# A change to a kernel

A Trainium2 kernel in Tile for eight cores. Each change is traced through the code before it is run; then its result is given, and at the end why.

## The inputs

From the reference program:

~~~python
kernel_name = 'mk_seq_preln_d1_jaxref_r8_f9361c'
~~~

The reference program's inputs, by name, type and shape, before any split over the cores:

~~~text
L0_attn_hidden_states: bfloat16 [4, 512, 512]
L0_attn_q_weight: bfloat16 [512, 512]
L0_attn_q_scale: bfloat16 [512]
L0_attn_k_weight: bfloat16 [128, 512]
L0_attn_k_scale: bfloat16 [128]
L0_attn_v_weight: bfloat16 [128, 512]
L0_attn_v_scale: bfloat16 [128]
L0_attn_o_weight: bfloat16 [512, 512]
L0_attn_o_scale: bfloat16 [512]
L0_ffn_w1: bfloat16 [1792, 512]
L0_ffn_mean_w1: bfloat16 [1792, 512]
L0_ffn_w2: bfloat16 [512, 1792]
L0_ffn_mean_w2: bfloat16 [512, 1792]
L0_ffn_w3: bfloat16 [1792, 512]
L0_ffn_mean_w3: bfloat16 [1792, 512]
~~~

## The kernel

This version passes the check below.

~~~python
from contextlib import ExitStack
import concourse.bass as bass
from concourse import masks, mybir
AX = ("core_a", "core_b", "hbm")
G8 = [list(range(8))]
F32 = mybir.dt.float32
BF = mybir.dt.bfloat16
F16 = mybir.dt.float16
ALU = mybir.AluOpType
ACT = mybir.ActivationFunctionType
X = mybir.AxisListType.X
HID = 512
INTER = 1792
SHI = INTER // 8
MSC = 256.0
TB = 2.0**50
TS = 2.0**50
def input_shard_spec():
    return {
        "L0_attn_hidden_states": (("core_a", "core_b"), None, None),
        "L0_attn_o_weight": (AX, None),
        "L0_attn_o_scale": (AX,),
        "L0_ffn_w1": (AX, None),
        "L0_ffn_mean_w1": (AX, None),
        "L0_ffn_w3": (AX, None),
        "L0_ffn_mean_w3": (AX, None),
        "L0_ffn_w2": (AX, None),
        "L0_ffn_mean_w2": (AX, None),
    }
def kernel(tc, ins, outs):
    nc = tc.nc
    out = outs[0]
    A = {k.replace("L0_attn_", "").replace("L0_ffn_", "f_"): v for k, v in ins.items()}
    ENG = mybir.EngineType
    with ExitStack() as es:
        const = es.enter_context(tc.sbuf_pool(name="const", bufs=1))
        wk2 = es.enter_context(tc.sbuf_pool(name="wk2", bufs=2))
        wkp = es.enter_context(tc.sbuf_pool(name="wkp", bufs=20))
        psx = es.enter_context(tc.psum_pool(name="psx", bufs=3))
        pmm = es.enter_context(tc.psum_pool(name="pmm", bufs=3))
        psm = es.enter_context(tc.psum_pool(name="psm", bufs=1))
        pss = es.enter_context(tc.psum_pool(name="pss", bufs=1))
        es.enter_context(tc.manual_schedule(engines={ENG.PE, ENG.Activation, ENG.DVE, ENG.Pool, ENG.SP}))
        x = A["hidden_states"]
        x_all = const.tile([128, 4, HID], BF, name="x_all")
        wn = const.tile([128, 6, HID], BF, name="wn")
        xv = x[0].rearrange("(t p) f -> p t f", p=128)
        qv = A["q_weight"][:, :].rearrange("(t p) f -> p t f", p=128)
        scb = const.tile([128, 8], BF, name="scb")
        nc.sync.dma_start(out=x_all[:, 0:2, :], in_=xv[:, 0:2, :])
        nc.scalar.dma_start(out=wn[:, 4, :], in_=A["k_weight"][:, :])
        nc.sync.dma_start(out=x_all[:, 2:4, :], in_=xv[:, 2:4, :])
        nc.sync.dma_start(out=wn[:, 0:2, :], in_=qv[:, 0:2, :])
        nc.scalar.dma_start(out=scb[:, 4:5], in_=A["k_scale"][:].rearrange("(p o) -> p o", o=1))
        nc.sync.dma_start(out=scb[:, 0:4], in_=A["q_scale"][:].rearrange("(t p) -> p t", p=128))
        nc.sync.dma_start(out=wn[:, 2:4, :], in_=qv[:, 2:4, :])
        fw = const.tile([112, 2, 2, HID], BF, name="fw")
        fm = const.tile([112, 2, 2, HID], BF, name="fm")
        for w, nm in ((0, "1"), (1, "3")):
            nc.sync.dma_start(out=fw[:, w, :, :], in_=A["f_w" + nm][:, :].rearrange("(c p) f -> p c f", p=112))
            nc.sync.dma_start(out=fm[:, w, :, :], in_=A["f_mean_w" + nm][:, :].rearrange("(c p) f -> p c f", p=112))
        fw2 = const.tile([128, 896], BF, name="fw2")
        fm2 = const.tile([128, 896], BF, name="fm2")
        nc.sync.dma_start(out=fw2[:], in_=A["f_w2"][:, :].rearrange("h (two f) -> (h two) f", two=2))
        nc.sync.dma_start(out=fm2[:], in_=A["f_mean_w2"][:, :].rearrange("h (two f) -> (h two) f", two=2))
        nc.sync.dma_start(out=wn[:, 5, :], in_=A["v_weight"][:, :])
        nc.sync.dma_start(out=scb[:, 5:6], in_=A["v_scale"][:].rearrange("(p o) -> p o", o=1))
        wo = const.tile([64, HID], BF, name="wo")
        nc.sync.dma_start(out=wo[:], in_=A["o_weight"][:, :])
        nc.sync.dma_start(out=scb[:64, 6:7], in_=A["o_scale"][:].rearrange("(p o) -> p o", o=1))
        wz = const.tile([128, 512], BF, name="wz")
        nc.vector.memset(wz[:].bitcast(F32), 0.0)
        half = const.tile([128, 1], F32, name="half")
        nc.vector.memset(half[:], -0.5)
        selq = const.tile([128, 2, 4, 4, 32], F16, name="selq")
        nc.vector.memset(selq[:].rearrange("p t r j s -> p (t r j s)").bitcast(F32), 0.0)
        selk = const.tile([128, 8, 32], F16, name="selk")
        nc.vector.memset(selk[:].rearrange("p g s -> p (g s)").bitcast(F32), 0.0)
        mpads = []
        for i in range(4):
            mp = const.tile([128, 4, 128], BF, name=f"mpad{i}")
            nc.vector.memset(mp[:].rearrange("p r s -> p (r s)").bitcast(F32), 0.0)
            mpads.append(mp)
        pid = nc.vector.partition_id()
        dume = const.tile([128, 1], F32, name="dume")
        nc.scalar.activation(out=dume[:], in_=half[:], func=ACT.Exp)
        id16 = const.tile([128, 128], F16, name="id16")
        masks.make_identity(nc, id16[:])
        WqT = const.tile([128, 2, 4, 4, 4, 32], F16, name="WqT")
        WkT = const.tile([128, 4, 8, 32], F16, name="WkT")
        nc.gpsimd.memset(WkT[:].rearrange("p k g s -> p (k g) s")[:, :, 16:32].bitcast(F32), 0.0)
        nc.gpsimd.memset(WqT[:].rearrange("p a k r j s -> p (a k r j) s")[:, :, 16:32].bitcast(F32), 0.0)
        idb = const.tile([128, 128], BF, name="idb")
        nc.vector.tensor_copy(out=idb[:], in_=id16[:])
        kb = const.tile([128, 1], F32, name="kb")
        idr = id16[:].rearrange("p (j s) -> p j s", s=32)
        nc.vector.tensor_reduce(out=kb[:], in_=idr[:, :, 16:17], axis=mybir.AxisListType.XY, op=ALU.add)
        nc.vector.tensor_scalar(out=kb[:], in0=kb[:], scalar1=MSC, scalar2=None, op0=ALU.mult)
        nc.vector.tensor_copy(out=selk[:, :, 0:16], in_=id16[:].rearrange("p (g s) -> p g s", s=16))
        for tp in range(2):
            for jl in range(2):
                nc.vector.tensor_copy(out=selq[:, tp, :, 2 * tp + jl, 0:16],
                                      in_=id16[:, jl * 64:(jl + 1) * 64].rearrange("p (r s) -> p r s", s=16))
        for i in range(6):
            wps = psx.tile([128, 512], F32, name="wps", tag="ex")
            nc.tensor.matmul(wps[:], lhsT=wz[:, 0:128], rhs=wz[:], start=True, stop=True)
        xnT = const.tile([128, 4, 512], F16, name="xnT")
        asum = const.tile([128, 8], F32, name="asum")
        cs = const.tile([128, 8], F32, name="cs")
        ch = const.tile([128, 8], F16, name="ch")
        WvT = const.tile([128, 4, 128], F16, name="WvT")
        def stats(xt, nm):
            st = wk2.tile([128, 6], F32, name="st" + nm)
            nc.vector.bn_stats(out=st[:], in_=xt)
            return st
        def rstd2(sts, nm):
            n = len(sts)
            mv = wk2.tile([128, n, 2], F32, name="mv" + nm)
            for i, st in enumerate(sts):
                nc.vector.bn_aggr(out=mv[:, i, :], in_=st[:])
            ve = wk2.tile([128, n], F32, name="ve" + nm)
            nc.vector.tensor_scalar(out=ve[:], in0=mv[:, :, 1], scalar1=1e-5, scalar2=None, op0=ALU.add)
            rs = wk2.tile([128, n], F32, name="rs" + nm)
            nc.gpsimd.tensor_tensor(out=rs[:], in0=ve[:], in1=half[:].to_broadcast([128, n]), op=ALU.pow)
            return mv, rs
        def wabs(t):
            src, n = (wn[:, t, :], 128) if t < 6 else (wo[:], 64)
            junk = wk2.tile([128, HID], BF, name="junk")
            nc.scalar.activation(out=junk[:n], in_=src, func=ACT.Abs, accum_out=asum[:n, t:t + 1])
        def wscale(lo, hi, n=128):
            nc.vector.scalar_tensor_tensor(out=cs[:n, lo:hi], in0=asum[:n, lo:hi], scalar=HID * 1e-8,
                                           in1=scb[:n, lo:hi], op0=ALU.max, op1=ALU.mult)
        idp = idb[:].rearrange("p (j r s) -> p r j s", j=2, r=4)
        def wtrans(t):
            if t == 4:
                tp = psx.tile([128, 4, 128], BF, name="wtp", tag="ex")
                for k in range(4):
                    nc.tensor.transpose(tp[:, k, :], wn[:, t, k * 128:(k + 1) * 128], idb[:])
                nc.scalar.activation(out=WkT[:].rearrange("p k g s -> p (k g) s")[:, :, 0:16],
                                     in_=tp[:].rearrange("p k (e s) -> p (k e) s", s=16), func=ACT.Sign)
            else:
                tp = psx.tile([128, 4, 4, 2, 16], F32, name="wtq", tag="ex")
                for k in range(4):
                    nc.tensor.matmul(tp[:, k], lhsT=wn[:, t, k * 128:(k + 1) * 128], rhs=idp, start=True, stop=True)
                j0 = 2 * (t % 2)
                nc.scalar.activation(out=WqT[:, t // 2].rearrange("p k r j s -> p (k r) j s")[:, :, j0:j0 + 2, 0:16],
                                     in_=tp[:].rearrange("p k r j s -> p (k r) j s"), func=ACT.Sign)
        sgs, Ds = {}, {}
        def wsat(t, dt):
            n = 128 if t < 6 else 64
            sg = const.tile([128, HID], dt, name=f"sg{t}")
            nc.gpsimd.tensor_scalar(out=sg[:n], in0=(wn[:, t, :] if t < 6 else wo[:]), scalar1=TS, scalar2=TS,
                                    op0=ALU.mult, op1=ALU.mult)
            sgs[t] = sg
        def wsg(t):
            n = 128 if t < 6 else 64
            nc.vector.tensor_scalar(out=sgs[t][:n], in0=sgs[t][:n], scalar1=1.0, scalar2=-1.0, op0=ALU.min, op1=ALU.max)
        def wD(t, dt):
            n = 128 if t < 6 else 64
            wscale(t, t + 1, n)
            D = const.tile([128, 128], dt, name=f"D{t}")
            idt = idb if dt == BF else id16
            nc.vector.tensor_scalar(out=D[:n, :n], in0=idt[:n, :n], scalar1=cs[:n, t:t + 1], scalar2=1.0 / HID,
                                    op0=ALU.mult, op1=ALU.mult)
            Ds[t] = D
        def wT(t, dst):
            n = 128 if t < 6 else 64
            tp = psm.tile([128, 4, n], F32, name=f"dtp{t}", tag="mx")
            for k in range(4):
                nc.tensor.matmul(tp[:, k, :], lhsT=sgs[t][:n, k * 128:(k + 1) * 128], rhs=Ds[t][:n, :n], start=True,
                                 stop=True)
            nc.scalar.copy(out=dst[:], in_=tp[:])
        cqk = const.tile([128, 2, 4], F32, name="cqk")
        ckp = const.tile([128, 2], F32, name="ckp")
        def kscale():
            wscale(4, 5)
            nc.vector.tensor_scalar(out=ch[:, 4:5], in0=cs[:, 4:5], scalar1=1.0 / HID, scalar2=None, op0=ALU.mult)
            ps = psm.tile([128, 2], F32, name="ckps", tag="mx")
            for a in range(2):
                nc.tensor.matmul(ps[:, a:a + 1], lhsT=selk[:, 4 * a:4 * a + 4, :].rearrange("p g s -> p (g s)"),
                                 rhs=ch[:, 4:5], start=True, stop=True)
            nc.vector.tensor_copy(out=ckp[:], in_=ps[:])
        def qsc_a(a):
            wscale(2 * a, 2 * a + 2)
            nc.vector.tensor_scalar(out=ch[:, 2 * a:2 * a + 2], in0=cs[:, 2 * a:2 * a + 2], scalar1=1.0 / HID, scalar2=None,
                                    op0=ALU.mult)
        def qsc_b(a):
            ps = psm.tile([128, 4], F32, name="cqps", tag="mx")
            for r in range(4):
                for tp in range(2):
                    nc.tensor.matmul(ps[:, r:r + 1], lhsT=selq[:, tp, r].rearrange("p j s -> p (j s)"),
                                     rhs=ch[:, 2 * a + tp:2 * a + tp + 1], start=tp == 0, stop=tp == 1)
            nc.vector.tensor_scalar(out=cqk[:, a, :], in0=ps[:], scalar1=0.25, scalar2=ckp[:, a:a + 1],
                                    op0=ALU.mult, op1=ALU.mult)
        def xnorm(t, mv, rs, i):
            xn = const.tile([128, HID], F16, name=f"xn{t}")
            nc.vector.tensor_scalar(out=xn[:], in0=x_all[:, t, :], scalar1=mv[:, i, 0:1], scalar2=rs[:, i:i + 1],
                                    op0=ALU.subtract, op1=ALU.mult)
            return xn
        def xtrans(t, xn):
            tp = pmm.tile([128, 4, 128], F16, name="tp", tag="mm")
            for k in range(4):
                nc.tensor.transpose(tp[:, k, :], xn[:, k * 128:(k + 1) * 128], id16[:])
            return tp
        def xevac(t, tp, act):
            dst = xnT[:, :, t * 128:(t + 1) * 128]
            if act:
                nc.scalar.copy(out=dst, in_=tp[:])
            else:
                nc.vector.tensor_copy(out=dst, in_=tp[:])
        KT = const.tile([128, 2, 512], F16, name="KT")
        KTm = const.tile([128, 2, 4, 512], F16, name="KTm")
        for a in range(2):
            nc.gpsimd.memset(KTm[:, a].rearrange("p j k -> p (j k)").bitcast(F32), 0.0)
        JO = (2, 3, 0, 1)
        def kproj(a, h, pool, tag):
            ps = pool.tile([128, 256], F32, name="kps", tag=tag)
            c = slice(h * 256, (h + 1) * 256)
            for k in range(4):
                nc.tensor.matmul(ps[:], lhsT=WkT[:, k, 4 * a:4 * a + 4, :].rearrange("p j s -> p (j s)"),
                                 rhs=xnT[:, k, c], start=k == 0, stop=k == 3)
            return ps
        KT = const.tile([128, 2, 512], F16, name="KT")
        def kevac(a, h, ps, act):
            o = KT[:, a, h * 256:(h + 1) * 256]
            if act:
                nc.scalar.activation(out=o, in_=ps[:], func=ACT.Identity, bias=kb[:])
            else:
                nc.vector.tensor_scalar(out=o, in0=ps[:], scalar1=kb[:], scalar2=None, op0=ALU.add)
        def kmask(a):
            for j in JO:
                g = slice(32 * j, 32 * j + 32)
                nc.gpsimd.tensor_copy(out=KTm[g, a, j, :], in_=KT[g, a, :])
        QT = const.tile([128, 2, 4, 256], F16, name="QT")
        xo = const.tile([128, 4, 256], F16, name="xo")
        def qproj(a, r, pool, tag):
            ps = pool.tile([128, 256], F32, name="qps", tag=tag)
            for k in range(4):
                nc.tensor.matmul(ps[:], lhsT=WqT[:, a, k, r].rearrange("p j s -> p (j s)"), rhs=xo[:, k, :],
                                 start=k == 0, stop=k == 3)
            nc.scalar.activation(out=QT[:, a, r, :], in_=ps[:], func=ACT.Copy, scale=cqk[:, a, r:r + 1])
        V = const.tile([128, 4, 8, 17], BF, name="V")
        vps = {}
        def vproj(pool, tag, ts):
            if ts[0] == 0:
                vpt = pool.tile([128, 4, 128], F32, name="vps", tag=tag)
                vps[0] = vpt
            ps = vps[0]
            for t in ts:
                for k in range(4):
                    nc.tensor.matmul(ps[:, t, :], lhsT=xnT[:, k, t * 128:(t + 1) * 128], rhs=WvT[:, k, :],
                                     start=k == 0, stop=k == 3)
            if ts[-1] == 3:
                nc.scalar.copy(out=V[:, :, :, 0:16], in_=ps[:].rearrange("p t (g d) -> p t g d", d=16))
        def warm(n):
            for i in range(n):
                wps = psm.tile([128, 512], F32, name="wps2", tag="mx")
                nc.tensor.matmul(wps[:], lhsT=wz[:, 0:128], rhs=wz[:], start=True, stop=True)
        wabs(4)
        wtrans(4)
        warm(2)
        s0 = stats(x_all[:, 0, :], "a")
        s1 = stats(x_all[:, 1, :], "b")
        mv0, rs0 = rstd2([s0, s1], "a")
        s2 = stats(x_all[:, 2, :], "c")
        s3 = stats(x_all[:, 3, :], "d")
        mv1, rs1 = rstd2([s2, s3], "b")
        wtrans(0)
        warm(2)
        wabs(0)
        wabs(1)
        kscale()
        xn0 = xnorm(0, mv0, rs0, 0)
        xn1 = xnorm(1, mv0, rs0, 1)
        tp0 = xtrans(0, xn0)
        tp1 = xtrans(1, xn1)
        xevac(0, tp0, True)
        xevac(1, tp1, True)
        xn2 = xnorm(2, mv1, rs1, 0)
        xn3 = xnorm(3, mv1, rs1, 1)
        wtrans(1)
        tp2 = xtrans(2, xn2)
        tp3 = xtrans(3, xn3)
        xevac(2, tp2, False)
        xevac(3, tp3, False)
        k0 = kproj(0, 0, psm, "mx")
        nc.vector.tensor_copy(out=xo[:], in_=xnT[:, :, bass.ds((pid % 2) * 256, 256)])
        qsc_a(0)
        k1 = kproj(0, 1, psx, "ex")
        kevac(0, 0, k0, True)
        kevac(0, 1, k1, False)
        qsc_b(0)
        wabs(5)
        qproj(0, 0, pmm, "mm")
        W13 = const.tile([128, 8, INTER], BF, name="W13")
        W2 = const.tile([128, 8, 14, 64], BF, name="W2")
        Wo = const.tile([128, 8, 4, 64], BF, name="Wo")
        sW13 = const.tile([128, 8, SHI], BF, name="sW13")
        sW2 = const.tile([128, 14, 64], BF, name="sW2")
        sWo = const.tile([128, 4, 64], BF, name="sWo")
        every = const.tile([128, 8, 8], F32, name="every")
        d = const.tile([112, 2, 2, HID], BF, name="d")
        d2 = const.tile([128, 896], BF, name="d2")
        co = const.tile([128, 4], F32, name="co")
        sd = const.tile([112, 2, 2, HID], BF, name="sd")
        sd2 = const.tile([128, 896], BF, name="sd2")
        nco = const.tile([128, 4], F32, name="nco")
        flat = lambda ap: ap.rearrange("p c f -> p (c f)")
        ones = const.tile([128, 128], F32, name="ones")
        nc.gpsimd.memset(ones[:], 1.0)
        part = const.tile([128, 8], F32, name="part")
        nc.gpsimd.memset(part[:], 0.0)
        nc.gpsimd.memset(V[:, :, :, 16:17], 1.0)
        def fp_d(w):
            a, b, o, t = (fw[:, w], fm[:, w], d[:, w], sd[:, w]) if w < 2 else (fw2[:], fm2[:], d2[:], sd2[:])
            nc.gpsimd.tensor_tensor(out=o, in0=a, in1=b, op=ALU.subtract)
            nc.gpsimd.tensor_scalar(out=t, in0=o, scalar1=TB, scalar2=TB, op0=ALU.mult, op1=ALU.mult)
        fp_d(0)
        kmask(0)
        wsat(5, BF)
        wsat(6, BF)
        fp_d(1)
        fp_d(2)
        pidg = nc.gpsimd.partition_id()
        x_own = const.tile([128, 2, HID], BF, name="x_own")
        def xown():
            nc.gpsimd.tensor_copy(out=x_own[:], in_=x_all[:, bass.ds((pidg % 2) * 2, 2), :])
        def fp_abs(w, h):
            n, m = (112, 512) if w < 2 else (128, 448)
            src = (flat(d[:, w]) if w < 2 else d2[:])[:, h * m:(h + 1) * m]
            jf = wk2.tile([128, 512], BF, name="junkf")
            nc.scalar.activation(out=jf[:n, :m], in_=src, func=ACT.Abs, accum_out=part[:n, 4 * h + w:4 * h + w + 1])
        def fp_x():
            with tc.collective(replica_groups=G8, shared_outs=[every[:]], sems=1) as cc:
                (s0,) = cc.sems
                inc = cc.remote_dma_broadcast_einops(every[:], part[:], remote_sem=s0, repeat="R p f -> S p R f")
                cc.wait_inc(s0, inc, acquire=[every[:]])
        tot = const.tile([128, 4], F32, name="tot")
        def fp_tot():
            nc.vector.tensor_reduce(out=tot[:], in_=every[:].rearrange("p r (h f) -> p f r h", h=2), axis=mybir.AxisListType.XY, op=ALU.add)
        def fp_coef():
            cps = psm.tile([128, 4], F32, name="cps", tag="mx")
            nc.tensor.matmul(cps[:], lhsT=ones[:], rhs=tot[:], start=True, stop=True)
            nc.vector.tensor_scalar(out=co[:], in0=cps[:], scalar1=1.0 / (HID * INTER), scalar2=None, op0=ALU.mult)
            nc.vector.tensor_scalar(out=nco[:], in0=co[:], scalar1=-1.0, scalar2=None, op0=ALU.mult)
        def fp_mix(w):
            n = 112 if w < 2 else 128
            t, b = (flat(sd[:, w]), flat(fm[:, w])) if w < 2 else (sd2[:], fm2[:])
            nc.vector.tensor_scalar(out=t, in0=t, scalar1=co[:n, w:w + 1], scalar2=nco[:n, w:w + 1], op0=ALU.min,
                                    op1=ALU.max)
            nc.gpsimd.tensor_tensor(out=t, in0=t, in1=b, op=ALU.add)
        def fp_w(w, b):
            tp = psm.tile([128, 2, SHI], BF, name="ftp", tag="mx")
            for kl in range(2):
                k = 2 * b + kl
                for c in range(2):
                    nc.tensor.transpose(tp[:, kl, c * 112:(c + 1) * 112], sd[:, w, c, k * 128:(k + 1) * 128],
                                        idb[:112, :112])
            nc.scalar.copy(out=sW13[:, w * 4 + 2 * b:w * 4 + 2 * b + 2, :], in_=tp[:])
        def fp_w2(lo, hi):
            tp = psm.tile([128, hi - lo, 128], BF, name="ftp2", tag="mx")
            for c in range(lo, hi):
                nc.tensor.transpose(tp[:, c - lo, :], sd2[:, c * 128:(c + 1) * 128], idb[:])
            nc.scalar.activation(out=sW2[:].rearrange("p (two c) h -> p two c h", two=2)[:, :, lo:hi, :],
                                 in_=tp[:].rearrange("p c (h two) -> p two c h", two=2), func=ACT.Copy, scale=0.5)
        def fp_gather():
            with tc.collective(replica_groups=G8, shared_outs=[W13[:], W2[:], Wo[:]], sems=3) as cc:
                s0, s1, s2 = cc.sems
                i2 = cc.remote_dma_broadcast_einops(Wo[:].rearrange("p r k h -> p r (k h)"),
                                                    sWo[:].rearrange("p k h -> p (k h)"), remote_sem=s2,
                                                    repeat="R p f -> S p R f")
                i0 = cc.remote_dma_broadcast_einops(W13[:], sW13[:], remote_sem=s0, repeat="R p k i -> S p k (R i)")
                i1 = cc.remote_dma_broadcast_einops(W2[:].rearrange("p r t h -> p r (t h)"),
                                                    sW2[:].rearrange("p t h -> p (t h)"), remote_sem=s1,
                                                    repeat="R p f -> S p R f")
                cc.wait_inc(s2, i2, acquire=[Wo[:]])
                cc.wait_inc(s0, i0, acquire=[W13[:]])
                cc.wait_inc(s1, i1, acquire=[W2[:]])
        shr = pss.tile([128, 512], F32, name="shr")
        Q2 = {}
        units = [(0, 0), (0, 1), (1, 0), (1, 1)]
        MROW = (0, 1, 2, 3)
        MHALF = ()
        EFULL = ()
        def M(step, jl):
            qt, a = units[step // 8]
            i = step % 4
            r = (step % 8) // 4 * 2 + i // 2
            jp = 1 - i % 2
            mp = mpads[qt * 2 + a]
            j = jp + 2 * jl
            ps = pmm.tile([128, 512], F32, name="mps", tag="mm")
            if step in MROW:
                g = slice(32 * j, 32 * j + 16)
            elif step in MHALF:
                g = slice(64 * jl, 64 * jl + 64)
            else:
                g = slice(0, 128)
            rhs = KT[g, a, :] if step in MROW else KTm[g, a, j, :]
            nc.tensor.matmul(ps[:], lhsT=QT[g, a, r, qt * 128:(qt + 1) * 128], rhs=rhs, start=True, stop=True)
            nc.vector.tensor_reduce(out=mp[:, r, 32 * j + 16:32 * j + 17], in_=ps[:], axis=X, op=ALU.max, negate=True)
        def T(hu):
            qt, a = units[hu // 2]
            rh = hu % 2
            mp = mpads[qt * 2 + a]
            mst = shr[:, 256:384].bitcast(BF).rearrange("p (r q) -> p r q", r=2)
            for rl in range(2):
                nc.tensor.transpose(mst[:, rl, :], mp[:, 2 * rh + rl, :], idb[:])
            q2 = wk2.tile([128, 2, 128], F16, name="q2")
            nc.vector.scalar_tensor_tensor(out=q2[:], in0=mst, scalar=1.0 / MSC,
                                           in1=QT[:, a, 2 * rh:2 * rh + 2, qt * 128:(qt + 1) * 128], op0=ALU.mult,
                                           op1=ALU.add)
            Q2[hu] = q2
        attn, PT, PVt = {}, {}, {}
        SP = {}
        def E_mm(e, jl, ktls):
            hu = e // 4
            a = units[hu // 2][1]
            j = e % 2 + 2 * jl
            if ktls[0] == 0:
                sps = psx.tile([128, 2, 256], F32, name="sps", tag="ex")
                SP[e, jl] = sps
            for ktl in ktls:
                kt = e % 4 // 2 * 2 + ktl
                g = slice(0, 128) if e in EFULL else slice(64 * jl, 64 * jl + 64)
                nc.tensor.matmul(SP[e, jl][:, ktl, :], lhsT=KTm[g, a, j, kt * 128:(kt + 1) * 128], rhs=Q2[hu][g],
                                 start=True, stop=True)
        def E_act(e, jl):
            p = wkp.tile([128, 2, 2, 128], BF, name="p")
            nc.scalar.activation(out=p[:].rearrange("p k r q -> p k (r q)"), in_=SP[e, jl][:], func=ACT.Exp)
            PT[e // 4, e % 2 + 2 * jl, e % 4 // 2] = p
        def ME(st):
            e = st - LAG
            m, x = st < 32, 0 <= e < 32
            pair = st in MHALF or st in MROW
            if m:
                M(st, 0)
            if m and pair:
                M(st, 1)
            if x and e in EFULL:
                E_mm(e, 0, (0, 1))
                E_act(e, 0)
            elif x:
                for ktl in range(2):
                    for jl in range(2):
                        E_mm(e, jl, (ktl,))
                for jl in range(2):
                    E_act(e, jl)
            if m and not pair:
                M(st, 1)
            if x and e in EFULL:
                E_mm(e, 1, (0, 1))
                E_act(e, 1)
        def PV(hu, j):
            a = units[hu // 2][1]
            pv = PVt[hu] = shr[:, 0:136].rearrange("p (m d) -> p m d", d=17)
            for rl in range(2):
                for kt in range(4):
                    nc.tensor.matmul(pv[:, j * 2 + rl, :], lhsT=PT[hu, j, kt // 2][:, kt % 2, rl, :],
                                     rhs=V[:, kt, 4 * a + j, :], start=kt == 0, stop=kt == 3)
        def norm(hu):
            qt, a = units[hu // 2]
            rh = hu % 2
            if qt not in attn:
                atn = wk2.tile([128, HID], BF, name="attn")
                attn[qt] = atn
            at, pv = attn[qt], PVt[hu]
            rec = wk2.tile([128, 8, 1], F32, name="rec")
            nc.vector.reciprocal(out=rec[:], in_=pv[:, :, 16:17])
            ov = at[:, a * 256:a * 256 + 256].rearrange("p (j r d) -> p j r d", r=4, d=16)[:, :, 2 * rh:2 * rh + 2, :]
            nc.vector.tensor_tensor(out=ov, in0=pv[:, :, 0:16].rearrange("p (j r) d -> p j r d", r=2),
                                    in1=rec[:].rearrange("p (j r) o -> p j r o", r=2).to_broadcast([128, 4, 2, 16]),
                                    op=ALU.mult)
        X1, HT, GG, AT, YP = {}, {}, {}, {}, {}
        def tail_a(qt, ks):
            at = attn[qt]
            if ks[0] == 0:
                atn = wk2.tile([128, 4, 128], BF, name="atT")
                AT[qt] = atn
            tp = (pmm if qt else psm).tile([128, len(ks), 128], BF, name="ttp", tag="mm" if qt else "mx")
            for i, k in enumerate(ks):
                nc.tensor.transpose(tp[:, i, :], at[:, k * 128:(k + 1) * 128], idb[:])
            nc.scalar.copy(out=AT[qt][:, ks[0]:ks[-1] + 1, :], in_=tp[:])
        def tail_y(qt, ks):
            if ks[0] == 0:
                ypt = psm.tile([128, 8, 64], F32, name="yp", tag="mx")
                YP[qt] = ypt
                nc.tensor.matmul(ypt[:].rearrange("p r h -> p (r h)"), lhsT=idb[:], rhs=x_own[:, qt, :], start=True,
                                 stop=False)
            for k in ks:
                nc.tensor.matmul(YP[qt][:], lhsT=AT[qt][:, k, :], rhs=Wo[:, :, k, :], start=False, stop=k == 3)
        def tail_b(qt):
            yp = YP[qt][:].rearrange("p r h -> p (r h)")
            mv, rs = rstd2([stats(yp, "c")], "c")
            x1 = wk2.tile([128, HID], F32, name="x1")
            nc.scalar.copy(out=x1[:], in_=yp)
            X1[qt] = x1
            return mv, rs
        HH = {}
        def tail_h(qt, mv, rs):
            h = wk2.tile([128, HID], BF, name="h")
            nc.vector.tensor_scalar(out=h[:], in0=X1[qt][:], scalar1=mv[:, 0, 0:1], scalar2=rs[:, 0:1],
                                    op0=ALU.subtract, op1=ALU.mult)
            HH[qt] = h
        def tail_c(qt):
            h = HH[qt]
            tp = psm.tile([128, 4, 128], BF, name="ttp", tag="mx")
            for k in range(4):
                nc.tensor.transpose(tp[:, k, :], h[:, k * 128:(k + 1) * 128], idb[:])
            hT = wk2.tile([128, 4, 128], BF, name="hT")
            nc.scalar.copy(out=hT[:], in_=tp[:])
            HT[qt] = hT
            G = wk2.tile([128, 14, 128], BF, name="G")
            GG[qt] = G
        def ffn(qt, m):
            hT, G = HT[qt], GG[qt]
            ps = pmm.tile([128, 2, 2, 128], F32, name="gu", tag="mm")
            for w in range(2):
                for ml in range(2):
                    it = 2 * m + ml
                    for k in range(4):
                        nc.tensor.matmul(ps[:, w, ml, :], lhsT=W13[:, w * 4 + k, it * 128:(it + 1) * 128],
                                         rhs=hT[:, k, :], start=k == 0, stop=k == 3)
            th = wk2.tile([128, 2, 128], BF, name="th")
            nc.scalar.activation(out=th[:], in_=ps[:, 0], func=ACT.Tanh, scale=0.5)
            sg = wk2.tile([128, 2, 128], F32, name="sgt")
            nc.vector.scalar_tensor_tensor(out=sg[:], in0=th[:], scalar=1.0, in1=ps[:, 0], op0=ALU.add, op1=ALU.mult)
            nc.vector.tensor_tensor(out=G[:, 2 * m:2 * m + 2, :], in0=sg[:], in1=ps[:, 1], op=ALU.mult)
        FO = {}
        def fin_mm(its):
            if its[0] == 0:
                fon = shr[:].rearrange("p (r h) -> p r h", r=8)
                FO[0] = fon
            for it in its:
                nc.tensor.matmul(FO[0], lhsT=GG[0][:, it, :], rhs=W2[:, :, it, :], start=it == 0, stop=it == 13)
        of = out[:, :, :].rearrange("b (hf qt q) f -> qt q (b hf) f", hf=2, qt=2)
        def send(qt, o, c0, n):
            oal = const.tile([128, 8, n], BF, name=f"oall{qt}_{c0}")
            with tc.collective(replica_groups=G8, shared_outs=[oal[:]], sems=1) as cc:
                (s0,) = cc.sems
                inc = cc.remote_dma_broadcast_einops(oal[:], o[:], remote_sem=s0, repeat="R p f -> S p R f")
                cc.wait_inc(s0, inc, acquire=[oal[:]])
            nc.sync.dma_start(out=of[qt, :, :, c0:c0 + n], in_=oal[:])
        def fin_out():
            o = const.tile([128, HID], BF, name="o0")
            nc.vector.tensor_tensor(out=o[:], in0=FO[0].rearrange("p r h -> p (r h)"), in1=X1[0][:], op=ALU.add)
            send(0, o, 0, HID)
        def fin_parts(parts):
            os_, oals, c0 = [], [], 0
            for n in parts:
                os_.append((c0, const.tile([128, n], BF, name=f"oh{c0}")))
                oals.append(const.tile([128, 8, n], BF, name=f"oall1_{c0}"))
                c0 += n
            with tc.collective(replica_groups=G8, shared_outs=[oal[:] for oal in oals], sems=len(parts)) as cc:
                incs = []
                for (c0, o), oal, sem, n in zip(os_, oals, cc.sems, parts):
                    fo = pmm.tile([128, n // 64, 64], F32, name="foh", tag="mm")
                    for it in range(14):
                        nc.tensor.matmul(fo[:], lhsT=GG[1][:, it, :], rhs=W2[:, c0 // 64:(c0 + n) // 64, it, :],
                                         start=it == 0, stop=it == 13)
                    nc.vector.tensor_tensor(out=o[:], in0=fo[:].rearrange("p r h -> p (r h)"),
                                            in1=X1[1][:, c0:c0 + n], op=ALU.add)
                    incs.append(cc.remote_dma_broadcast_einops(oal[:], o[:], remote_sem=sem, repeat="R p f -> S p R f"))
                for (c0, o), oal, sem, n, inc in zip(os_, oals, cc.sems, parts, incs):
                    cc.wait_inc(sem, inc, acquire=[oal[:]])
                    nc.sync.dma_start(out=of[1, :, :, c0:c0 + n], in_=oal[:])
        rest, mr = {}, {}
        LAG = 6
        F = {}
        def at_step(st, *fs):
            F.setdefault(st, []).extend(fs)
        def stash(dct, key, fn):
            dct[key] = fn()
        def k1p(h, pool, tag):
            kevac(1, h, kproj(1, h, pool, tag), True)
        at_step(0, lambda: qproj(0, 1, psm, "mx"), lambda: wtrans(2), lambda: wabs(2))
        at_step(1, lambda: qproj(0, 2, psx, "ex"), lambda: fp_abs(0, 0))
        at_step(2, lambda: wtrans(3), lambda: k1p(0, psm, "mx"), lambda: wabs(3), lambda: wsg(5))
        at_step(3, lambda: qproj(0, 3, psm, "mx"), lambda: qsc_a(1), lambda: fp_abs(0, 1), lambda: wD(5, BF))
        at_step(4, lambda: k1p(1, psx, "ex"), lambda: qsc_b(1), lambda: kmask(1), lambda: fp_abs(1, 0))
        at_step(5, lambda: qproj(1, 0, psm, "mx"), lambda: fp_abs(1, 1))
        at_step(6, lambda: wT(5, WvT))
        at_step(7, lambda: qproj(1, 1, psm, "mx"), lambda: fp_abs(2, 0))
        at_step(8, lambda: vproj(psm, "mx", (0, 1)))
        at_step(9, lambda: vproj(psm, "mx", (2, 3)), lambda: fp_abs(2, 1), fp_x, xown)
        at_step(10, lambda: qproj(1, 2, psm, "mx"))
        at_step(11, lambda: wabs(6), lambda: wsg(6))
        at_step(12, lambda: qproj(1, 3, psm, "mx"), fp_tot)
        at_step(13, fp_coef)
        at_step(14, lambda: fp_mix(0), lambda: wD(6, BF))
        at_step(15, lambda: fp_mix(1), lambda: wT(6, sWo))
        at_step(16, lambda: fp_mix(2), lambda: fp_w(0, 0))
        at_step(17, lambda: fp_w(0, 1))
        at_step(18, lambda: fp_w(1, 0))
        at_step(19, lambda: fp_w(1, 1))
        at_step(20, lambda: fp_w2(0, 4))
        at_step(21, lambda: fp_w2(4, 7), fp_gather)
        for hu in range(7):
            o = 4 * hu + LAG
            at_step(o + 4, lambda hu=hu: PV(hu, 0), lambda hu=hu: PV(hu, 1))
            at_step(o + 5, lambda hu=hu: PV(hu, 2), lambda hu=hu: PV(hu, 3))
            at_step(o + 6, lambda hu=hu: norm(hu))
        at_step(23, lambda: tail_a(0, (0, 1)))
        at_step(25, lambda: tail_a(0, (2, 3)))
        at_step(26, lambda: tail_y(0, (0, 1, 2, 3)), lambda: stash(mr, 0, lambda: tail_b(0)))
        at_step(27, lambda: tail_h(0, *mr[0]))
        at_step(28, lambda: tail_c(0))
        at_step(29, lambda: ffn(0, 0))
        at_step(31, lambda: ffn(0, 1))
        at_step(33, lambda: ffn(0, 2))
        at_step(34, lambda: ffn(0, 3))
        at_step(35, lambda: ffn(0, 4))
        at_step(36, lambda: tail_a(1, (0, 1)))
        at_step(37, lambda: tail_y(1, (0, 1)), lambda: PV(7, 0), lambda: PV(7, 2), lambda: PV(7, 1), lambda: PV(7, 3),
                lambda: norm(7),  lambda: ffn(0, 5), lambda: tail_a(1, (2, 3)),  lambda: ffn(0, 6), lambda: tail_y(1, (2, 3)),
                lambda: stash(mr, 1, lambda: tail_b(1)),  lambda: fin_mm(range(0, 10)),
                lambda: tail_h(1, *mr[1]), lambda: tail_c(1), lambda: fin_mm(range(10, 14)), lambda: fin_out())
        for m in range(7):
            at_step(46, lambda m=m: ffn(1, m))
        at_step(47, lambda: fin_parts((256, 256)))
        for st in range(48):
            ME(st)
            if st % 4 == 0 and 4 <= st <= 32:
                T(st // 4 - 1)
            for f in F.get(st, []):
                f()
~~~

## The check

Each version is built for the chip and then run in the instruction-level simulator with its race detector on. The run must end, and the outputs must be finite and agree with the reference within bounds. A version can fail by a data race, a semaphore race, a deadlock, NaN or inf, wrong values, a read of memory that it has not written, or a refusal by the build. The simulator fills memory that was never written with NaN and refuses most reads of bytes that still belong to an earlier tile. Tile gives a tile its slot at its first write; tiles of one tag take their slots in the order in which the code first writes them, while other ready work may be reordered; a deadlock over slots is found when the kernel is built.

## Change 1, to the kernel above

~~~diff
--- before.py
+++ after.py
@@ -380,8 +380,6 @@
         Q2 = {}
         units = [(0, 0), (0, 1), (1, 0), (1, 1)]
         MROW = (0, 1, 2, 3)
-        MHALF = ()
-        EFULL = ()
         def M(step, jl):
             qt, a = units[step // 8]
             i = step % 4
@@ -392,8 +390,6 @@
             ps = pmm.tile([128, 512], F32, name="mps", tag="mm")
             if step in MROW:
                 g = slice(32 * j, 32 * j + 16)
-            elif step in MHALF:
-                g = slice(64 * jl, 64 * jl + 64)
             else:
                 g = slice(0, 128)
             rhs = KT[g, a, :] if step in MROW else KTm[g, a, j, :]
@@ -422,35 +418,30 @@
                 SP[e, jl] = sps
             for ktl in ktls:
                 kt = e % 4 // 2 * 2 + ktl
-                g = slice(0, 128) if e in EFULL else slice(64 * jl, 64 * jl + 64)
+                g = slice(64 * jl, 64 * jl + 64)
                 nc.tensor.matmul(SP[e, jl][:, ktl, :], lhsT=KTm[g, a, j, kt * 128:(kt + 1) * 128], rhs=Q2[hu][g],
                                  start=True, stop=True)
         def E_act(e, jl):
             p = wkp.tile([128, 2, 2, 128], BF, name="p")
             nc.scalar.activation(out=p[:].rearrange("p k r q -> p k (r q)"), in_=SP[e, jl][:], func=ACT.Exp)
             PT[e // 4, e % 2 + 2 * jl, e % 4 // 2] = p
-        def ME(st):
-            e = st - LAG
-            m, x = st < 32, 0 <= e < 32
-            pair = st in MHALF or st in MROW
-            if m:
-                M(st, 0)
-            if m and pair:
+        def E(e):
+            for ktl in range(2):
+                for jl in range(2):
+                    E_mm(e, jl, (ktl,))
+            for jl in range(2):
+                E_act(e, jl)
+        def ME(st, es, mid):
+            pair = st in MROW
+            M(st, 0)
+            if pair:
                 M(st, 1)
-            if x and e in EFULL:
-                E_mm(e, 0, (0, 1))
-                E_act(e, 0)
-            elif x:
-                for ktl in range(2):
-                    for jl in range(2):
-                        E_mm(e, jl, (ktl,))
-                for jl in range(2):
-                    E_act(e, jl)
-            if m and not pair:
+            for e in es:
+                E(e)
+            for f in mid:
+                f()
+            if not pair:
                 M(st, 1)
-            if x and e in EFULL:
-                E_mm(e, 1, (0, 1))
-                E_act(e, 1)
         def PV(hu, j):
             a = units[hu // 2][1]
             pv = PVt[hu] = shr[:, 0:136].rearrange("p (m d) -> p m d", d=17)
@@ -602,25 +593,53 @@
             at_step(o + 6, lambda hu=hu: norm(hu))
         at_step(23, lambda: tail_a(0, (0, 1)))
         at_step(25, lambda: tail_a(0, (2, 3)))
-        at_step(26, lambda: tail_y(0, (0, 1, 2, 3)), lambda: stash(mr, 0, lambda: tail_b(0)))
+        at_step(26, lambda: tail_y(0, (2, 3)), lambda: stash(mr, 0, lambda: tail_b(0)))
         at_step(27, lambda: tail_h(0, *mr[0]))
         at_step(28, lambda: tail_c(0))
         at_step(29, lambda: ffn(0, 0))
-        at_step(31, lambda: ffn(0, 1))
-        at_step(33, lambda: ffn(0, 2))
-        at_step(34, lambda: ffn(0, 3))
-        at_step(35, lambda: ffn(0, 4))
-        at_step(36, lambda: tail_a(1, (0, 1)))
-        at_step(37, lambda: tail_y(1, (0, 1)), lambda: PV(7, 0), lambda: PV(7, 2), lambda: PV(7, 1), lambda: PV(7, 3),
-                lambda: norm(7),  lambda: ffn(0, 5), lambda: tail_a(1, (2, 3)),  lambda: ffn(0, 6), lambda: tail_y(1, (2, 3)),
-                lambda: stash(mr, 1, lambda: tail_b(1)),  lambda: fin_mm(range(0, 10)),
-                lambda: tail_h(1, *mr[1]), lambda: tail_c(1), lambda: fin_mm(range(10, 14)), lambda: fin_out())
-        for m in range(7):
-            at_step(46, lambda m=m: ffn(1, m))
-        at_step(47, lambda: fin_parts((256, 256)))
-        for st in range(48):
-            ME(st)
-            if st % 4 == 0 and 4 <= st <= 32:
+        ESCHED = {e + LAG: [e] for e in range(24)}
+        ESCHED.update({28: [22, 23], 29: [24], 30: [25, 26], 31: [27]})
+        MID = {}
+        MID[26] = [lambda: tail_y(0, (0, 1))]
+        for st in range(32):
+            ME(st, ESCHED.get(st, []), MID.get(st, []))
+            if st % 4 == 0 and st:
                 T(st // 4 - 1)
             for f in F.get(st, []):
                 f()
+        ffn(0, 1)
+        T(7)
+        PV(6, 0)
+        PV(6, 2)
+        ffn(0, 2)
+        E(28)
+        PV(6, 1)
+        PV(6, 3)
+        E(29)
+        norm(6)
+        ffn(0, 3)
+        E(30)
+        ffn(0, 4)
+        E(31)
+        tail_a(1, (0, 1))
+        PV(7, 0)
+        PV(7, 2)
+        tail_y(1, (0, 1))
+        ffn(0, 5)
+        PV(7, 1)
+        PV(7, 3)
+        norm(7)
+        ffn(0, 6)
+        tail_a(1, (2, 3))
+        fin_mm(range(0, 2))
+        tail_y(1, (2, 3))
+        mr[1] = tail_b(1)
+        fin_mm(range(2, 10))
+        tail_h(1, *mr[1])
+        fin_mm(range(10, 12))
+        tail_c(1)
+        fin_mm(range(12, 14))
+        fin_out()
+        for m in range(7):
+            ffn(1, m)
+        fin_parts((256, 256))
~~~

### Trace

1. The diff, hunk by hunk.
   - `MHALF` and `EFULL` are removed, along with the `elif` in `M` and the choice of `g` in `E_mm`. Both were empty tuples. Tags `mm` (pmm, 3 banks) and `ex` (psx, 3) are touched.
   - `E(e)` is new. `ME(st, es, mid)` now takes a list of E units and a list of callbacks run before the second `M`.
   - Step 26 splits `tail_y(0, ...)`: `(0, 1)` goes to `MID[26]` and `(2, 3)` stays in F. This touches psm tag `mx` (1 bank) and `x_own`, `AT[0]`, `Wo`.
   - The F entries at steps 31, 33 to 37, 46 and 47 that stood after `ffn(0, 0)` are deleted. `ESCHED` and `MID` are added.
   - The loop becomes `range(32)` instead of `range(48)`, and a straight-line tail follows it. This touches `shr`, `PT`, `Q2`, `attn`, `GG` and `X1`.

2. Does dropping `MHALF`/`EFULL` change any operand? Membership in `()` is always false, so `g` in `E_mm` was always `slice(64 * jl, 64 * jl + 64)`, and `M` already took the row or full form. `pair` still equals `st in MROW`. The operands are the same.

3. Does ESCHED run each unit exactly once, after its `Q2`?
   - Base: step 6 gives e=0, step 7 gives e=1, step 18 gives e=12, step 27 gives e=21. The update overwrites 28 with [22, 23] and 29 with [24], then adds 30: [25, 26] and 31: [27]. The tail runs 28, 29, 30, 31. All of 0..31 appear once.
   - `Q2[5]` comes from `T(5)` at st=24, before e=20 at 26. `Q2[6]` comes from `T(6)` at st=28, after `ME(28)`, and E(24) is at 29. `T(7)` precedes `E(28)` in the tail, and M steps 28 to 31 precede it.
   - `q2` has two buffers: `T(7)` reuses the slot of `Q2[5]`, whose last reader is E(23) at step 28. This holds.

4. Can the `p` ring of 20 slots close a cycle? Each E writes two tiles, so unit e needs as many tiles released as units 0 to e-10 hold. E(24) needs unit 14 (hu 3), read by PV at steps 22 and 23. E(27) at 31 needs unit 17 (hu 4), read at 26 and 27. E(30) and E(31) need units 20 and 21 (hu 5), read by `PV(5, ...)` at steps 30 and 31. Every release is issued before its reuse. In psx, E(22) and E(23) in one step need four tiles on three slots, but the two exponentials of 22 are issued before 23's matmuls are evacuated and depend only on 22's own matmuls. No cycle.

5. Does the split `tail_y(0)` read what exists? `tail_a(0, (0, 1))` runs at 23 and `(2, 3)` at 25, so `AT[0]` is full before `MID[26]`. `Wo` is gathered at 21. The open group sits in `yp`, psm's only bank. Between it and `tail_y(0, (2, 3))` come `M(26, 1)` in pmm and `PV(4, 0)`, `PV(4, 1)` in `shr`. No other `mx` tile is written, so the accumulation bits of that bank are not cleared.

6. Which F entries does `range(32)` no longer reach? The unchanged loop is:
   `for hu in range(7): o = 4 * hu + LAG`, with PV at o+4 and o+5 and `norm(hu)` at o+6.
   - hu=0: o=6, PV at 10 and 11, norm at 12.
   - hu=4: o=22, PV at 26 and 27, norm at 28.
   - hu=5: o=26, PV at 30 and 31, norm at 32.
   - hu=6: o=30, PV at 34 and 35, norm at 36.

   With `for st in range(32)` the last st is 31, so F[32], F[34], F[35] and F[36] are never executed.

7. Does the tail supply them? It holds `PV(6, 0)`, `PV(6, 2)`, `PV(6, 1)`, `PV(6, 3)`, `norm(6)`, then the four `PV(7, ...)` and `norm(7)`. There is no `norm(5)` anywhere in it, nor in `MID`, whose only key is 26. `norm(5)` is lost. `PV(6, 0)` then overwrites `shr[:, 0:136]`, whose hu 5 sums were never read.

8. What did `norm(5)` write? `units[5 // 2]` is (1, 0), so qt=1, a=0, rh=1. `ov` is `at[:, 0:256]` viewed as (j, r=4, d=16) with r 2 and 3: columns 32–63, 96–127, 160–191 and 224–255 of `attn[1]`. `norm(4)` writes r 0 and 1 of the same block; `norm(6)` and `norm(7)` write columns 256–511. So 128 columns of the tile have no writer.

9. Do those bytes hold anything? `attn` is in wk2 with `bufs=2`, its tag is its own name, and there are exactly two such tiles: qt=0 from `norm(0)` and qt=1 from `norm(4)`. The second takes the untouched slot, so these bytes were never written and hold the NaN fill.

10. Who reads them? `tail_a(1, (0, 1))` transposes `at[:, 0:128]` and `at[:, 128:256]`. The first transpose covers columns 32–63 and 96–127, both unwritten. A transpose is a matmul against identity, as the Trainium skill says on its TensorE page, so the NaN would pass into `AT[1]`, `tail_y(1)`, `X1[1]` and the qt=1 output. The unwritten read comes first.

11. The remaining tail, briefly. `fin_mm(range(0, 2))` opens a group in all of `shr` after `norm(7)`, and no later `T` or `PV` touches that bank; `it` runs 0..13 across the calls once. `tail_y(1)` keeps psm's bank from `(0, 1)` to `(2, 3)`, and the code between uses pmm (`ffn`, and `tail_a` with qt=1) or `shr`. `tail_b(1)` evacuates before `tail_c(1)` takes `mx`. `ffn(0, 0)` to `ffn(0, 6)` each appear once. These hold.

12. Weighing: the schedule, slots and PSUM groups close. The dropped `norm(5)` is certain on every schedule, and is first met when `tail_a(1, (0, 1))` reads half-written `attn[1]`. The forecast is a failure by a read of never-written memory; the same fault could instead be named by the NaN that follows from it.

Verdict before the run: it reads memory that it has not written, or goes out of bounds (chance of passing: 3 in 100).

### Result

The version produced NaN or inf.

~~~text
concourse.bass_interp.WorkerFailure: Worker process crashed during simulation: 1 (exit code 1), 2 (exit code 1), 3 (exit code 1), 4 (exit code 1), 5 (exit code 1), 6 (exit code 1), 7 (exit code 1), 8 (exit code 1)
Worker 1 raised bass_rust.NonfiniteError: ttp_1502 has 16384 nan elements, 50%
(The other workers' errors are in this exception's `raised`, and on stderr.)
~~~

## Trying a fix

Steps 6 to 10 found this fault. ttp_1502 fits the [128, 2, 128] tile of tail_a(1, (0, 1)): the columns missed by norm(5) become 64 partitions of 256 values, 16384, or 50%. The repair must run norm(5) after PV(5, 3) and before PV(6, 0).

~~~diff
--- before.py
+++ after.py
@@ -610,4 +610,5 @@
         ffn(0, 1)
         T(7)
+        norm(5)
         PV(6, 0)
         PV(6, 2)
~~~

All four PV(5, ...) calls have finished writing shr[:, 0:136] by step 31, and T(7) writes only columns 256 to 383. The added norm(5) therefore reads complete sums and fills the missing half of attn[1] columns 0 to 255 before tail_a(1, (0, 1)). It adds one more rec tile in a ring of two, whose earlier readers are already issued. The PSUM groups and the exponential ring stay as traced, so a hidden second fault is the main remaining risk. Chance of passing: 94 in 100.

The patched version passed the check.

The run confirms the cure: with `norm(5)` issued between `T(7)` and `PV(6, 0)` the check passes, and no second fault showed. It was not run on a chip. The patch undoes no line of the change and adds only the lost call. Directly after the loop, before `ffn(0, 1)`, would serve too by the code, since the `PV(5, ...)` calls have been issued by then; this run did not test that place.

## Why change 1 failed

By the check's rule, unwritten SBUF holds NaN, and by the code only executed entries write it. Before the change, `for st in range(48)` reached the `norm(5)` entry at step 32 and so protected these columns. On a chip the harm is real by the code, though not run: the hu 5 result is lost, stale SBUF bytes take its place, and the second-half output is wrong.

The trace in hindsight. Steps 6 to 9 decided it and hold.

The sentence of step 10, "The unwritten read comes first", holds as the order of events but not as the fault that the check names. The forecast of step 12, "a failure by a read of never-written memory", is wrong: the message is a `NonfiniteError` on the transposed result, so the check did not stop at the read. Step 12 did name that NaN as the alternative.

Step 7 overstates in "`PV(6, 0)` then overwrites `shr[:, 0:136]`": that call writes only `pv[:, 0:2, :]`, columns 0 to 33, and it takes the four `PV(6, ...)` calls to overwrite the range. The loss of `norm(5)` does not depend on this.

The pass of the patched version agrees with steps 3 to 5 and 11: the slots, the PSUM groups and the split `tail_y(0)` close in this simulator.

To carry over. When a step loop is shortened and its late steps are unrolled by hand, list every entry scheduled at or past the new bound, computed offsets such as `o + 6` included, and find each one in the code that still runs, or show that nothing needs it.
